# A change to a kernel

A Trainium2 kernel in raw Bass. Each change is traced through the code before it is run; then its result is given, and at the end why.

## The inputs

From the reference program:

~~~python
kernel_name = 'mk_rec_standalone_d1_rec_r8_8636de'
_drawn_inputs = setup_inputs
def setup_inputs(seed: int=0):
    np.random.seed(seed)
    _w = jnp.asarray
    def _rec_inputs():
        import jax
        import jax.numpy as jnp
        _rk = jax.random.key(seed)
        r_bottom_output = -0.000185639 + 0.999941 * jax.random.normal(jax.random.fold_in(_rk, 1), (2048, 27, 128), jnp.float32)
        return r_bottom_output
    r_bottom_output = _rec_inputs()
    def _L0_rec_setup():
        import jax, jax.numpy as jnp
        import numpy as np
        BATCH, NUM_INPUTS, EMB = (4096, 27, 128)
        TOP_SIZES = [1024, 1024, 512, 256, 1]
        INPUT_DIMS = NUM_INPUTS * (NUM_INPUTS - 1) // 2 + EMB + 1
        _TRIL_R, _TRIL_C = np.tril_indices(NUM_INPUTS, k=-1)
        key = jax.random.key(seed)
        ks = jax.random.split(key, 12)
        inp = {'bottom_output': jax.random.normal(ks[0], (BATCH, NUM_INPUTS, EMB), jnp.float32)}
        dims = [INPUT_DIMS] + TOP_SIZES
        for i in range(5):
            fan_in, fan_out = (dims[i], dims[i + 1])
            W = jax.random.normal(ks[1 + 2 * i], (fan_out, fan_in), jnp.float32) * np.sqrt(2.0 / (fan_in + fan_out))
            b = jax.random.normal(ks[2 + 2 * i], (fan_out,), jnp.float32) * np.sqrt(1.0 / fan_out)
            if i == 0:
                W = W.at[:, -1].set(0.0)
            inp[f'W{i}'] = W
            inp[f'b{i}'] = b
        return inp
    _L0_rec_all = _L0_rec_setup()
    _L0_rec_in = {k: v for k, v in _L0_rec_all.items() if k in ('W0', 'b0', 'W1', 'b1', 'W2', 'b2', 'W3', 'b3', 'W4', 'b4')}
    del _L0_rec_all
    return {'r_bottom_output': r_bottom_output, 'L0_rec_W0': _L0_rec_in['W0'], 'L0_rec_b0': _L0_rec_in['b0'], 'L0_rec_W1': _L0_rec_in['W1'], 'L0_rec_b1': _L0_rec_in['b1'], 'L0_rec_W2': _L0_rec_in['W2'], 'L0_rec_b2': _L0_rec_in['b2'], 'L0_rec_W3': _L0_rec_in['W3'], 'L0_rec_b3': _L0_rec_in['b3'], 'L0_rec_W4': _L0_rec_in['W4'], 'L0_rec_b4': _L0_rec_in['b4']}
def setup_inputs(seed=0):
    import zlib
    import numpy as np
    out = dict(_drawn_inputs(seed))
    spreads = {}
    factors = {'L0_rec_b0': 8.0, 'L0_rec_b1': 8.0, 'L0_rec_b2': 4.431}
    for name, (base, spread) in spreads.items():
        noise = np.random.default_rng([zlib.crc32(name.encode()), seed]).standard_normal(out[name].shape)
        drawn = base * np.exp(spread * noise) if base else spread * noise
        out[name] = jnp.asarray(drawn.astype(out[name].dtype))
    for name, factor in factors.items():
        out[name] = (out[name] * factor).astype(out[name].dtype)
    return out
~~~

## The kernel

This version passes the check below. Parts that the changes do not touch are left out, as marked.

~~~python
import numpy as np
import concourse.bass as bass
from concourse import mybir
from contextlib import ExitStack
BATCH, INPUTS, EMB = 2048, 27, 128
SIZES = [1024, 1024, 512, 256]
P = 128
CHUNK = 512
CHUNKS = BATCH // CHUNK
SUB = 128
SUBS = CHUNK // SUB
GROUP = 4
QUAD = P // GROUP
SLICE_GROUPS = 8
HALF_GROUPS = SLICE_GROUPS // 2
SCOLS = SLICE_GROUPS * GROUP * INPUTS
EVEN = INPUTS + INPUTS % 2
GCOLS = GROUP * EVEN
USED = (GROUP - 1) * QUAD + INPUTS
BANK = 512
SLICES_SUB = SUB // (GROUP * SLICE_GROUPS)
SLICES = SUBS * SLICES_SUB
HALVES = 2 * SLICES
SQUARES = ((1, 12), (2, 6), (4, 3))
CORNERS = (8, 3)
ENDS = INPUTS - 25
DIAG = QUAD + 1
PAIR_SLOTS = sum(n * side * side for n, side in SQUARES + (CORNERS,)) + INPUTS * ENDS
PAIR_OPS = len(SQUARES) + 2
PAIR_TILES = 3
PAIRS_TILE = PAIR_SLOTS // PAIR_TILES
assert PAIR_SLOTS == PAIR_TILES * PAIRS_TILE and PAIRS_TILE < P
KT0 = 1 + PAIR_TILES
ZERO_ROW = PAIRS_TILE
XSLOTS = 4
KT1, KT2, KT3 = SIZES[0] // P, SIZES[1] // P, SIZES[2] // P
MT0, MT1, MT2, MT3 = (s // P for s in SIZES)
TILES = MT0 + MT1 + MT2 + MT3
LOAD = 1024
W0_LOADS = KT0
W2_LOADS = KT2 * SIZES[2] // LOAD
assert SIZES[0] == KT1 * P == KT3 * SIZES[3] == LOAD and MT1 % 2 == 0 and SLICES % XSLOTS == 0
def slot_pairs():
    slots = []
    for n, side in SQUARES:
        slots += [(2 * side * b + i, 2 * side * b + side + 1 + j)
                  for b in range(n) for i in range(side) for j in range(side)]
    n, side = CORNERS
    slots += [(side * b + i, side * b + 1 + j) for b in range(n) for i in range(side) for j in range(side)]
    slots += [(i, INPUTS - ENDS + j) for i in range(INPUTS) for j in range(ENDS)]
    return slots
# ... lines 52 to 63 left out
def rec_program(nc, x_t, x0_t, w0, w1, w2, w3, w4, biases, b4, out):
    f32, f32r = mybir.dt.float32, mybir.dt.float32r
    ALU = mybir.AluOpType
    ACT = mybir.ActivationFunctionType
    ctx = ExitStack()
    with ctx:
        def sb(name, shape, dt=f32):
            return ctx.enter_context(nc.sbuf_tensor(name, shape, dt))
        def sem(name):
            return ctx.enter_context(nc.semaphore(name))
        with nc.sbuf_tensor("w0raw", [P, KT0, SIZES[0]], f32) as w0raw, \
                nc.sbuf_tensor("w2raw", [P, KT2 * SIZES[2]], f32) as w2raw, \
                nc.sbuf_tensor("w3raw", [P, KT3 * SIZES[3]], f32) as w3raw:
# ... lines 77 to 82 left out
        w1_parts = nc.dram_tensor("w1_parts", [MT1, P, 2, KT1 * P], f32, kind="Internal").ap()
# ... lines 84 to 88 left out
        ident = sb("ident", [P, P])
        xraw = sb("xraw", [P, XSLOTS, SCOLS])
        with nc.sbuf_tensor("xpad", [P, 2 * XSLOTS, SLICE_GROUPS * GROUP, QUAD], f32) as xpad:
            pass
        xs = sb("xs", [P, XSLOTS, 2, SLICE_GROUPS * GROUP, QUAD], f32r)
        x0raw = sb("x0raw", [P, CHUNK])
        grams2 = sb("grams2", [P, 2, SLICE_GROUPS, 2, INPUTS])
        grams = sb("grams", [P, SUB // GROUP, INPUTS])
        turned = sb("turned", [P, INPUTS, QUAD])
        pairs = sb("pairs", [P, PAIR_TILES * PAIRS_TILE])
        featH, featL = sb("featH", [P, KT0, CHUNK], f32r), sb("featL", [P, KT0, CHUNK], f32r)
        h1h, h1l = sb("h1h", [P, MT0, CHUNK], f32r), sb("h1l", [P, MT0, CHUNK], f32r)
        h2h, h2l = sb("h2h", [P, 2, CHUNK], f32r), sb("h2l", [P, 2, CHUNK], f32r)
        act_out = sb("act_out", [P, 2, CHUNK])
        y = stage[0:1, :, :].rearrange("o a b -> o (a b)")
        H3 = MT0 - MT2
        work = ctx.enter_context(nc.psum_tensor("work", [P, 2, BANK], f32))
        acc = ctx.enter_context(nc.psum_tensor("acc", [P, 4, BANK], f32))
        gps = ctx.enter_context(nc.psum_tensor("gps", [P, 2, BANK], f32))
        small_in = sem("small_in")
        w0_in = [sem(f"w0_in{n}") for n in range(W0_LOADS)]
        w2_in, w3_in = [sem(f"w2_in{n}") for n in range(W2_LOADS)], sem("w3_in")
        w_in = [sem(f"w_in{i}") for i in range(2)]
        x_in = [sem(f"x_in{i}") for i in range(XSLOTS)]
        x0_in = sem("x0_in")
        ident_zero, ident_done, zero_done = sem("ident_zero"), sem("ident_done"), sem("zero_done")
        table_in = sem("table_in")
        xpads_zero, pads_done = sem("xpads_zero"), sem("pads_done")
        w0_hi, w0_done = sem("w0_hi"), sem("w0_done")
        w1_hi, w1_done = sem("w1_hi"), sem("w1_done")
        w2_hi, w2_done = sem("w2_hi"), sem("w2_done")
        w3_hi, w3_done = sem("w3_hi"), sem("w3_done")
        w1_kept = [sem(f"w1_kept{i}") for i in range(2)]
        w1_in = [sem(f"w1_in{i}") for i in range(2)]
        w4_hi, w4_done = sem("w4_hi"), sem("w4_done")
        xpad_done = sem("xpad_done")
        xh_done, xl_done = sem("xh_done"), sem("xl_done")
        gram_done, grams_out, half_sums = sem("gram_done"), sem("grams_out"), sem("half_sums")
        turned_done, pairs_done = sem("turned_done"), sem("pairs_done")
        pairs_t, pairs_hi, pairs_lo = sem("pairs_t"), sem("pairs_hi"), sem("pairs_lo")
        dense_hi, dense_done = sem("dense_hi"), sem("dense_done")
        left_done, left_relu = sem("left_done"), sem("left_relu")
        left_hi, left_split = sem("left_hi"), sem("left_split")
        tile_done, relu_done = sem("tile_done"), sem("relu_done")
        hi_done, split_done = sem("hi_done"), sem("split_done")
        logits_done, y_done, out_done = sem("logits_done"), sem("y_done"), sem("out_done")
        def ge(eng, s, value):
            if not (isinstance(value, int) and value <= 0):
                eng.wait_ge(s, value)
        def at_first(c):
            return isinstance(c, int) and c == 0
        def by_sample(buf, p):
            return buf[:, p % XSLOTS, :].rearrange("p (b n) -> p b n", n=INPUTS)
        def w0_piece(buf, n):
            width = SIZES[0] // W0_LOADS
            return buf[:, :, n * width:(n + 1) * width]
        def w2_part(buf, n):
            return buf[:, n * LOAD:(n + 1) * LOAD]
        def parts(g, p):
            return SLICES * (g - 1) + p + 1
        def kept(m):
            return 16 * (m // 2 + 1)
        def refilled(c, m):
            return 16 * (MT1 // 2 * (c - 1) + m // 2 + 1)
        EARLY = 2
        def nth(c, layer, m, more=True):
            if layer == 0 and m < EARLY:
                return m if at_first(c) else TILES * c + (m - EARLY if m == 0 else m)
            first = {0: 0, 1: MT0, 2: MT0 + MT1, 3: MT0 + MT1 + MT2 + (1 if more else 0)}
            return TILES * c + first[layer] + m
        def slot(layer, m, more=True):
            return nth(0, layer, m, more) % 2 if (layer, m) != (0, 1) else 1
        L0_STEPS = KT0 * (MT0 - EARLY)
        L1_STEPS = KT1 * MT1
        STEPS = L0_STEPS + L1_STEPS + MT2 * KT2
        TURN_BEHIND = 10
        def plan(starts, gap, last):
            half_at, turn_at, step = {}, {}, None
            for h in range(HALVES):
                step = starts[h] if h < len(starts) else step + 3
                sub, behind = divmod(h - 1 - TURN_BEHIND, 2 * SLICES_SUB)
                if behind == 0 and sub >= 0:
                    turn_at[step] = sub
                    step += gap
                half_at[step] = h
            turn_at[last] = SUBS - 1
            assert sorted(turn_at.values()) == list(range(SUBS)) and max(half_at) < last < STEPS
            return half_at, turn_at
        plans = [plan([3, 8, 13, 18, 23], 2, STEPS - 2)] + [plan([1], 3, STEPS - 6)] * (CHUNKS - 2) + [({}, {})]
        def before(c, step):
            half_at, turn_at = plans[c]
            return (sum(x < step for x in half_at), sum(x < step for x in turn_at))
        LEFT, RIGHT = slice(0, CHUNK // 2), slice(CHUNK // 2, CHUNK)
        SMALL_AFTER = 9
        W0_AFTER = [5, 7, 8, 10]
        W0_HI_AFTER = [4, 7, 9, 11]
        W4_AT = 12
        WARM = 15
        TRANSPOSE_AT = SLICES_SUB + 2
        LAST_TURN = 4
        def columns(c):
            return RIGHT if at_first(c) else slice(0, CHUNK)
        AHEAD = XSLOTS - 1
        def loads_at(m):
            return range(2 * m + 2 * XSLOTS + 2, min(2 * m + 2 * XSLOTS + 4, SLICES))
        def pair_bank(first):
            return acc[:, 2, :] if first else gps[:, 0, :]
        def first_banks(p):
            banks = gps[:, :, :], acc[:, 0:2, :], work[:, :, :]
            return banks[p % 3]
        def banks_used(p):
            return p - 3
        def first_grams(s):
            return grams2[:, :, :, :, :].rearrange("p a g t n -> p (a g t) n") if s % 2 else grams[:, :, :]
        block = ctx.enter_context(nc.Block())
        W1_AT = {38: 2, 50: 3, 62: 4, 74: 5, 86: 6, 98: 7}
        W2_AT = {34: 0, 54: 1, 78: 2, 102: 3}
        W3_AT = 106
        assert all(L0_STEPS + KT1 + (KT1 + MT2) * (m - 2) < at < L0_STEPS + KT1 + (KT1 + MT2) * (m - 1) - MT2
                   for at, m in W1_AT.items())
        def interleave(c, on_half, on_turn, on_tile, after_tile, on_step=lambda step: None):
            half_at, turn_at = plans[c]
            step = 0
            def passed(steps):
                nonlocal step
                for step in range(step, step + steps):
                    if step in half_at:
                        on_half(half_at[step])
                    if step in turn_at:
                        on_turn(turn_at[step])
                    on_step(step)
                step += 1
            for m in range(EARLY, MT0):
                passed(KT0)
                on_tile(0, m)
            for m in range(MT1):
                passed(KT1)
                on_tile(1, m)
                if m:
                    passed(MT2)
                after_tile(m)
            passed(MT2)
        @block.sync
        def _(sp):
            def load_x(g, p):
                n = SLICES * g + p
                if isinstance(g, int) and n < SLICES + XSLOTS:
                    ge(sp, xpad_done, n - XSLOTS + 1)
                elif p < XSLOTS:
                    sp.wait_ge(gram_done, 2 * (n - XSLOTS + 1))
                else:
                    sp.wait_ge(xl_done, parts(g, p - XSLOTS))
                sp.dma_start(xraw[:, p % XSLOTS, :], x_t[n, :, :]).then_inc(x_in[p % XSLOTS], 16)
            def load_x0(g):
                ge(sp, dense_done, g)
                sp.dma_start(x0raw[:, :], x0_t[g, :, :]).then_inc(x0_in, 16)
            def load_w1(m):
                if m >= 2:
                    sp.wait_ge(w1_done, m - 1)
                sp.dma_start(stage[:, m % 2, :], w1[m, :, :]).then_inc(w_in[m % 2], 16)
            def keep_w1(m):
                sp.wait_ge(w1_done, m + 1)
                sp.dma_start(w1_parts[m, :, :, :], w1s[:, m % 2, :, :].bitcast(f32)).then_inc(w1_kept[m % 2], 16)
            def refill_w1(c, m):
                sp.wait_ge(w1_kept[m % 2], kept(m))
                sp.wait_ge(tile_done, nth(c, 1, m - 2) + 1 if m >= 2 else nth(c - 1, 1, MT1 - 2 + m) + 1)
                sp.dma_start(w1s[:, m % 2, :, :].bitcast(f32), w1_parts[m, :, :, :]).then_inc(w1_in[m % 2], 16)
            for p in range(SLICES):
                load_x(0, p)
                if p == SMALL_AFTER:
                    sp.dma_start(bias[:, :], biases).then_inc(small_in, 16)
                    sp.dma_start(w4raw[:, :, :], w4).then_inc(small_in, 16)
                    sp.dma_start(bias4[:, :], b4.to_broadcast([P, 1])).then_inc(small_in, 16)
                if p in W0_AFTER:
                    n = W0_AFTER.index(p)
                    sp.dma_start(w0_piece(w0raw, n), w0_piece(w0.rearrange("k p m -> p k m"), n)).then_inc(w0_in[n], 16)
                if p == W0_AFTER[0] + 1:
                    load_x0(0)
            for p in range(2):
                load_x(1, p)
            for m in range(2):
                load_w1(m)
            for p in range(2, XSLOTS):
                load_x(1, p)
            for n in range(W2_LOADS):
                sp.dma_start(w2_part(w2raw, n), w2[n, :, :]).then_inc(w2_in[n], 16)
            sp.dma_start(w3raw[:, :], w3).then_inc(w3_in, 16)
            load_x0(1)
            def body(c):
                more, later = c + 1 < CHUNKS, c + 2 < CHUNKS
                for m in range(2 if c else 0):
                    refill_w1(c, m)
                if c == 0:
                    x_before_keep = {0: (4, 5), 1: (6, 7, 8), 2: (9, 10), 3: (11, 12), 4: (13, 14), 5: (15,)}
                elif more:
                    for p in range(XSLOTS, 2 * XSLOTS + 2):
                        load_x(c + 1, p)
                for m in range(MT1):
                    if c == 0:
                        for p in x_before_keep.get(m, ()):
                            load_x(c + 1, p)
                        keep_w1(m)
                        if m + 2 < MT1:
                            load_w1(m + 2)
                    else:
                        if m + 2 < MT1:
                            refill_w1(c, m + 2)
                        for p in loads_at(m) if more else []:
                            load_x(c + 1, p)
                    if later and m == 3:
                        load_x0(c + 2)
                if later:
                    for p in range(XSLOTS):
                        load_x(c + 2, p)
            for c in range(CHUNKS):
                body(c)
            sp.wait_ge(y_done, CHUNKS)
            sp.dma_start(out.rearrange("(o p) t -> o (p t)", o=1), y[:, :]).then_inc(out_done, 16)
            sp.wait_ge(out_done, 16)
        @block.gpsimd
        def _(pool):
            pool.memset(ident[:, :], 0.0).then_inc(ident_zero, 1)
            pool.wait_ge(ident_zero, 1)
            pool.affine_select(out=ident[:, :], in_=ident[:, :], compare_op=ALU.not_equal, fill=1.0, base=0,
                               pattern=[[-1, P]], channel_multiplier=1).then_inc(ident_done, 1)
        @block.scalar
        def _(act):
            def grams_from_psum(g, h):
                n = HALVES * g + h
                act.wait_ge(gram_done, n + 1)
                if h % 2 == 0 and h >= 4:
                    act.wait_ge(half_sums, SLICES * (g - 1) + h // 2 - 1)
                at = h % 2 * HALF_GROUPS
                for q in range(GROUP):
                    rows = slice(q * QUAD, min((q + 1) * QUAD, USED))
                    src = gps[rows].rearrange("p b (g w) -> p (b g) w", w=2 * P)[:, :, 0:2 * GCOLS]
                    src = src.rearrange("p g (t c) -> p g t c", c=GCOLS)
                    last = act.activation(grams2[rows, h // 2 % 2, at:at + HALF_GROUPS, :, :],
                                          src[:, :, :, q * EVEN:q * EVEN + INPUTS], ACT.Copy)
                last.then_inc(grams_out, 1)
            def first_from_psum(p):
                act.wait_ge(gram_done, 2 * (p + 1))
# ... lines 331 to 334 left out
                for q in range(GROUP):
# ... lines 336 to 339 left out
                    last = act.activation(dst, src[:, :, :, q * INPUTS:(q + 1) * INPUTS], ACT.Copy)
                last.then_inc(grams_out, 2)
            def pairs_hi_part(g, s, first=False):
                act.wait_ge(pairs_t, SUBS * g + s + 1)
                dst = featH[0:PAIRS_TILE, 1:KT0, s * SUB:(s + 1) * SUB]
                src = pair_bank(first)[0:PAIRS_TILE, 0:PAIR_TILES * SUB].rearrange("p (t b) -> p t b", b=SUB)
                act.activation(dst, src, ACT.Copy).then_inc(pairs_hi, 1)
            def relu(c, layer, m, bank, more=True):
                n, row = nth(c, layer, m, more), [0, MT0, MT0 + MT1, MT0 + MT1 + MT2][layer] + m
                act.wait_ge(tile_done, n + 1)
                ge(act, split_done, n - 1)
                cols = columns(c) if layer == 0 else slice(0, CHUNK)
                act.activation(act_out[:, slot(layer, m, more), cols], bank[:, cols], ACT.Relu,
                               bias=bias[:, row:row + 1]).then_inc(relu_done, 1)
            def relu_left(m):
                act.wait_ge(left_done, m + 1)
                ge(act, left_split, m - 1)
                act.activation(act_out[:, m % 2, LEFT], work[:, m % 2, LEFT], ACT.Relu, bias=bias[:, m:m + 1])\
                   .then_inc(left_relu, 1)
            def w0_hi_part(n):
                act.wait_ge(w0_in[n], 16)
                act.activation(w0_piece(w0h, n), w0_piece(w0raw, n), ACT.Copy).then_inc(w0_hi, 1)
            def w2_hi_part(n):
                act.wait_ge(w2_in[n], 16)
                act.activation(w2_part(w2h, n), w2_part(w2raw, n), ACT.Copy).then_inc(w2_hi, 1)
            def w3_hi_part():
                act.wait_ge(w3_in, 16)
                act.activation(w3h[:, :], w3raw[:, :], ACT.Copy).then_inc(w3_hi, 1)
            def w1_hi_part(m):
                act.wait_ge(w_in[m % 2], kept(m))
                if m >= 2:
                    act.wait_ge(tile_done, nth(0, 1, m - 2) + 1)
                    act.wait_ge(w1_kept[m % 2], kept(m - 2))
                act.activation(w1s[:, m % 2, 0, :], stage[:, m % 2, :], ACT.Copy).then_inc(w1_hi, 1)
# ... lines 374 to 377 left out
            for p in range(SLICES):
                first_from_psum(p)
                if p >= TRANSPOSE_AT and (p - TRANSPOSE_AT) % SLICES_SUB == 0:
                    pairs_hi_part(0, (p - TRANSPOSE_AT) // SLICES_SUB, True)
                if p in W0_HI_AFTER:
                    w0_hi_part(W0_HI_AFTER.index(p))
                if p == W4_AT:
                    act.wait_ge(small_in, 48)
                    act.activation(w4s[:, :, 0:1], w4raw[:, :, :], ACT.Copy).then_inc(w4_hi, 1)
            for m in range(MT0):
                if m == LAST_TURN:
                    pairs_hi_part(0, SUBS - 1, True)
                relu_left(m)
                if m in (3, 5):
                    w1_hi_part(m // 2 - 1)
            def body(c, more):
                def on_half(h):
                    if more:
                        grams_from_psum(c + 1, h)
                def on_turn(s):
                    if more:
                        pairs_hi_part(c + 1, s)
                def on_tile(layer, m):
                    relu(c, layer, m, work[:, m % 2, :])
                def after_tile(m):
                    pass
                def on_step(step):
                    if c == 0 and step in W1_AT:
                        w1_hi_part(W1_AT[step])
                    if c == 0 and step in W2_AT:
                        w2_hi_part(W2_AT[step])
                    if c == 0 and step == W3_AT:
                        w3_hi_part()
                interleave(c, on_half, on_turn, on_tile, after_tile, on_step)
                for m in range(MT2):
                    relu(c, 2, m, acc[:, m, :])
                if more:
                    relu(c + 1, 0, 0, work[:, 0, :])
                for m in range(MT3):
                    relu(c, 3, m, acc[:, m, :], more)
                if more:
                    relu(c + 1, 0, 1, work[:, 1, :])
            for m in range(EARLY):
                relu(0, 0, m, work[:, m, :])
            for c in range(CHUNKS):
                body(c, c + 1 < CHUNKS)
        @block.vector
        def _(dve):
            for i in range(XSLOTS):
                dve.memset(xpad[:, 2 * i:2 * i + 2, :, INPUTS:], 0.0).then_inc(xpads_zero, 1)
            def input_parts(g, p):
                n = SLICES * g + p
                hi, lo = xs[:, p % XSLOTS, 0, :, 0:INPUTS], xs[:, p % XSLOTS, 1, :, 0:INPUTS]
                dve.wait_ge(x_in[p % XSLOTS], 16 * (SLICES // XSLOTS * g + p // XSLOTS + 1))
                ge(dve, gram_done, 2 * (n - XSLOTS + 1))
                dve.tensor_copy(hi, by_sample(xraw, p)).then_inc(xh_done, 1)
                dve.wait_ge(xh_done, parts(g, p))
                dve.tensor_tensor(lo, by_sample(xraw, p), hi.bitcast(f32), ALU.subtract).then_inc(xl_done, 1)
            def dense_parts(g):
                dve.wait_ge(x0_in, 16 * (g + 1))
                dve.tensor_copy(featH[:, 0, :], x0raw[:, :]).then_inc(dense_hi, 1)
                dve.wait_ge(dense_hi, g + 1)
                dve.tensor_tensor(featL[:, 0, :], x0raw[:, :], featH[:, 0, :].bitcast(f32), ALU.subtract)\
                   .then_inc(dense_done, 1)
            def half_sum(g, p):
                n = SLICES * g + p
                dve.wait_ge(grams_out, 2 * (n + 1))
                ge(dve, turned_done, SUBS * g + p // SLICES_SUB)
                at = p % SLICES_SUB * SLICE_GROUPS
                dve.scalar_tensor_tensor(out=grams[0:USED, at:at + SLICE_GROUPS, :],
                                         in0=grams2[0:USED, p % 2, :, 0, :], scalar=0.5,
                                         in1=grams2[0:USED, p % 2, :, 1, :], op0=ALU.mult, op1=ALU.add)\
                   .then_inc(half_sums, 1)
            def rectangles():
                v = turned[:, 0, 0:1]
                def both(at, col, blocks, apart, rows, cols):
                    size = blocks * rows * cols
                    dst = pairs[:, at:at + size].rearrange("p (b i j) -> p b i j", i=rows, j=cols)
                    direct = bass.AP(v.tensor, v.offset + col,
                                     [v.ap[0], (apart * DIAG, blocks), (QUAD, rows), (1, cols)])
                    across = bass.AP(v.tensor, v.offset + col * QUAD,
                                     [v.ap[0], (apart * DIAG, blocks), (1, rows), (QUAD, cols)])
                    return dst, direct, across
# ... lines 461 to 467 left out
                yield both(at, INPUTS - ENDS, 1, 0, INPUTS, ENDS)
            def first_pairs(s):
                dve.wait_ge(grams_out, 2 * SLICES_SUB * (s + 1))
                ge(dve, pairs_done, PAIR_OPS * s)
                dve.transpose(turned[:, :, :], first_grams(s).rearrange("p g m -> p m g")).then_inc(turned_done, 1)
                dve.wait_ge(turned_done, s + 1)
                ge(dve, pairs_t, s)
                for dst, one, _ in rectangles():
                    dve.tensor_copy(dst, one).then_inc(pairs_done, 1)
            def pair_products(g, s):
                n = SUBS * g + s
                dve.wait_ge(half_sums, SLICES_SUB * (n + 1 - SUBS))
                dve.wait_ge(pairs_done, PAIR_OPS * n)
                dve.transpose(turned[:, :, :], grams[:, :, :].rearrange("p g m -> p m g")).then_inc(turned_done, 1)
                dve.wait_ge(turned_done, n + 1)
                dve.wait_ge(pairs_t, n)
                for dst, one, other in rectangles():
                    dve.tensor_tensor(dst, one, other, ALU.add).then_inc(pairs_done, 1)
            def half_point(g, h):
                p = h // 2
                if h % 2 == 0:
                    ahead = AHEAD if g > 1 else AHEAD - 1
                    if p + ahead < SLICES:
                        input_parts(g, p + ahead)
                else:
                    half_sum(g, p)
                    if p % SLICES_SUB == SLICES_SUB - 1:
                        pair_products(g, p // SLICES_SUB)
            def pairs_lo_part(g, s, first=False):
                dve.wait_ge(pairs_hi, SUBS * g + s + 1)
                at = slice(s * SUB, (s + 1) * SUB)
                src = pair_bank(first)[0:PAIRS_TILE, 0:PAIR_TILES * SUB].rearrange("p (t b) -> p t b", b=SUB)
                dve.tensor_tensor(featL[0:PAIRS_TILE, 1:KT0, at], src, featH[0:PAIRS_TILE, 1:KT0, at].bitcast(f32),
                                  ALU.subtract).then_inc(pairs_lo, 1)
            def split(c, layer, m, hi, lo, more=True):
                n, cols = nth(c, layer, m, more), columns(c) if layer == 0 else slice(0, CHUNK)
                full, hi, lo = act_out[:, slot(layer, m, more), cols], hi[:, cols], lo[:, cols]
                dve.wait_ge(relu_done, n + 1)
                dve.tensor_copy(hi, full).then_inc(hi_done, 1)
                dve.wait_ge(hi_done, n + 1)
                dve.tensor_tensor(lo, full, hi.bitcast(f32), ALU.subtract).then_inc(split_done, 1)
            def answers(c):
                dve.wait_ge(logits_done, c + 1)
                dst = y[:, :].rearrange("o (p t) -> o t p", t=CHUNKS * SUBS)[:, c * SUBS:(c + 1) * SUBS, :]
                dve.tensor_scalar(dst, acc[0:1, 3, :].rearrange("o (s p) -> o s p", p=SUB), bias4[0:1, 0:1], None,
                                  ALU.add).then_inc(y_done, 1)
            def split_left(m):
                full, hi, lo = act_out[:, m % 2, LEFT], h1h[:, m, LEFT], h1l[:, m, LEFT]
                dve.wait_ge(left_relu, m + 1)
                dve.tensor_copy(hi, full).then_inc(left_hi, 1)
                dve.wait_ge(left_hi, m + 1)
                dve.tensor_tensor(lo, full, hi.bitcast(f32), ALU.subtract).then_inc(left_split, 1)
            def w0_lo_part(n):
                dve.wait_ge(w0_hi, n + 1)
                dve.tensor_tensor(w0_piece(w0l, n), w0_piece(w0raw, n), w0_piece(w0h, n).bitcast(f32),
                                  ALU.subtract).then_inc(w0_done, 1)
            def w1_lo_part(m):
                dve.wait_ge(w1_hi, m + 1)
                dve.tensor_tensor(w1s[:, m % 2, 1, :], stage[:, m % 2, :], w1s[:, m % 2, 0, :].bitcast(f32),
                                  ALU.subtract).then_inc(w1_done, 1)
            def w2_lo_part(n):
                dve.wait_ge(w2_hi, n + 1)
                dve.tensor_tensor(w2_part(w2l, n), w2_part(w2raw, n), w2_part(w2h, n).bitcast(f32), ALU.subtract)\
                   .then_inc(w2_done, 1)
            def w3_lo_part():
                dve.wait_ge(w3_hi, 1)
                dve.tensor_tensor(w3l[:, :], w3raw[:, :], w3h[:, :].bitcast(f32), ALU.subtract).then_inc(w3_done, 1)
            def zero_pads(i):
                dve.wait_ge(gram_done, 2 * (SLICES - 2 * (XSLOTS - 1 - i)))
                dve.memset(xs[:, i, :, :, INPUTS:].bitcast(f32), 0.0).then_inc(pads_done, 1)
            def pad_input(p):
                dve.wait_ge(x_in[p % XSLOTS], 16 * (p // XSLOTS + 1))
                ge(dve, gram_done, 2 * (p - 2 * XSLOTS + 1))
                dve.tensor_copy(xpad[:, p % (2 * XSLOTS), :, 0:INPUTS], by_sample(xraw, p)).then_inc(xpad_done, 1)
            dve.memset(featH[:, KT0 - 1, :].bitcast(f32), 0.0).then_inc(zero_done, 1)
            dve.memset(featL[:, KT0 - 1, :].bitcast(f32), 0.0).then_inc(zero_done, 1)
            dve.wait_ge(zero_done, 2)
            dve.wait_ge(xpads_zero, XSLOTS)
            for p in range(8):
                pad_input(p)
            first_pairs(0)
            for p in range(8, 10):
                pad_input(p)
            w0_lo_part(0)
            pad_input(10)
            pairs_lo_part(0, 0, True)
            pad_input(11)
            first_pairs(1)
            pad_input(12)
            dense_parts(0)
            w0_lo_part(1)
            pad_input(13)
            pairs_lo_part(0, 1, True)
            pad_input(14)
            w0_lo_part(2)
            pad_input(15)
            first_pairs(2)
            w0_lo_part(3)
            dve.wait_ge(w4_hi, 1)
            dve.tensor_tensor(w4s[:, :, 1:2], w4raw[:, :, :], w4s[:, :, 0:1].bitcast(f32), ALU.subtract)\
               .then_inc(w4_done, 1)
            zero_pads(0)
            input_parts(1, 0)
            pairs_lo_part(0, 2, True)
            first_pairs(3)
            split_left(0)
            split_left(1)
            zero_pads(1)
            input_parts(1, 1)
            split_left(2)
            split_left(3)
            pairs_lo_part(0, 3, True)
            split_left(4)
            split_left(5)
            w1_lo_part(0)
            split_left(6)
            split_left(7)
            for i in range(2, XSLOTS):
                zero_pads(i)
            def body(c, more):
                def on_half(h):
                    if more:
                        half_point(c + 1, h)
                def on_turn(s):
                    if more:
                        pairs_lo_part(c + 1, s)
                def on_tile(layer, m):
                    if layer == 0:
                        split(c, 0, m, h1h[:, m, :], h1l[:, m, :])
                        if c and m == EARLY + 1:
                            answers(c - 1)
                        if c == 0 and m == MT0 - 1:
                            w1_lo_part(1)
                    else:
                        split(c, 1, m, h2h[:, m % 2, :], h2l[:, m % 2, :])
                def after_tile(m):
                    if more and m == 2:
                        dense_parts(c + 1)
                def on_step(step):
                    if c == 0 and step in W1_AT:
                        w1_lo_part(W1_AT[step])
                    if c == 0 and step in W2_AT:
                        w2_lo_part(W2_AT[step])
                    if c == 0 and step == W3_AT:
                        w3_lo_part()
                interleave(c, on_half, on_turn, on_tile, after_tile, on_step)
                for m in range(MT2):
                    split(c, 2, m, h1h[:, H3 + m, :], h1l[:, H3 + m, :])
                if more:
                    split(c + 1, 0, 0, h1h[:, 0, :], h1l[:, 0, :])
                later = c + 2 < CHUNKS
                if later:
                    input_parts(c + 2, 0)
                for m in range(MT3):
                    split(c, 3, m, h2h[:, m, :], h2l[:, m, :], more)
                if later:
                    input_parts(c + 2, 1)
                if more:
                    split(c + 1, 0, 1, h1h[:, 1, :], h1l[:, 1, :])
                if later:
                    input_parts(c + 2, 2)
                if not more:
                    answers(c)
# ... lines 631 to 635 left out
        def _(pe):
            def product(dst, wh, wl, ah, al, start, stop):
                pe.matmul(dst, wl, ah, start=start, stop=False)
                pe.matmul(dst, wh, ah, start=False, stop=False)
                return pe.matmul(dst, wh, al, start=False, stop=stop)
            def first_gram(p):
                pe.wait_ge(xpad_done, p + 1)
                ge(pe, grams_out, 2 * (banks_used(p) + 1))
                for k in range(SLICE_GROUPS):
                    four = xpad[:, p % (2 * XSLOTS), k * GROUP:(k + 1) * GROUP, :]
                    at = k % HALF_GROUPS * GROUP * INPUTS
                    last = pe.matmul(first_banks(p)[:, k // HALF_GROUPS, at:at + GROUP * INPUTS],
                                     four.rearrange("p b n -> p (b n)"), four[:, :, 0:INPUTS], start=True, stop=True)
                last.then_inc(gram_done, 2)
            def gram_half(g, h, turned_before):
                n, p = HALVES * g + h, h // 2
                pe.wait_ge(xl_done, parts(g, p))
                pe.wait_ge(grams_out, n)
                pe.wait_ge(pairs_lo, SUBS * g + turned_before)
                for j in range(HALF_GROUPS):
                    k = h % 2 * HALF_GROUPS + j
                    four = slice(k * GROUP, (k + 1) * GROUP)
                    last = pe.matmul(gps[0:USED, j // 2, j % 2 * 2 * P:j % 2 * 2 * P + 2 * GCOLS],
                                     xs[:, p % XSLOTS, 0, four, :].rearrange("p b n -> p (b n)")[:, 0:USED],
                                     xs[:, p % XSLOTS, :, four, 0:EVEN], start=True, stop=True)
                last.then_inc(gram_done, 1)
            def transpose_pairs(g, s, halves_before, first=False):
                pe.wait_ge(pairs_done, PAIR_OPS * (SUBS * g + s + 1))
                if first:
                    ge(pe, pairs_lo, s)
                else:
                    pe.wait_ge(grams_out, HALVES * g + halves_before)
                for t in range(PAIR_TILES):
                    last = pe.transpose(pair_bank(first)[0:PAIRS_TILE, t * SUB:(t + 1) * SUB],
                                        pairs[:, t * PAIRS_TILE:(t + 1) * PAIRS_TILE], ident[:, :])
                last.then_inc(pairs_t, 1)
            def layer0_products(m, samples, after_step=lambda: None):
                cols = slice(m * P, (m + 1) * P)
                for k in range(KT0):
                    rows = slice(0, P if k == 0 else PAIRS_TILE if k < KT0 - 1 else ZERO_ROW + 1)
                    last = product(work[:, m % 2, samples], w0h[rows, k, cols], w0l[rows, k, cols],
                                   featH[rows, k, samples], featL[rows, k, samples], k == 0, k == KT0 - 1)
                    if k < KT0 - 1:
                        after_step()
                return last
            def layer0_left(m):
                if m == 0:
                    pe.wait_ge(grams_out, 2 * (SLICES - 1))
                    pe.wait_ge(dense_done, 1)
                    pe.wait_ge(pairs_lo, SUBS // 2)
                if m % (MT0 // W0_LOADS) == 0:
                    pe.wait_ge(w0_done, m // (MT0 // W0_LOADS) + 1)
                ge(pe, left_relu, m - 1)
                layer0_products(m, LEFT).then_inc(left_done, 1)
            def layer0(c, m, after_step=lambda: None):
                if m == 0:
                    pe.wait_ge(dense_done, c + 1)
                    pe.wait_ge(pairs_lo, SUBS * (c + 1))
                if at_first(c) and m < EARLY:
                    pe.wait_ge(left_relu, MT0 - 1 + m)
                if m >= EARLY:
                    pe.wait_ge(relu_done, nth(c, 0, m) - 1)
                layer0_products(m, columns(c), after_step).then_inc(tile_done, 1)
            def layer1(c, m, k):
# ... lines 700 to 712 left out
                if k == KT1 - 1:
                    last.then_inc(tile_done, 1)
            def layer2(c, k, after_step):
                pe.wait_ge(split_done, nth(c, 1, k) + 1)
                if c == 0 and k % 2 == 0:
                    pe.wait_ge(w2_done, k // 2 + 1)
                for m in range(MT2):
# ... lines 720 to 722 left out
                    if k == KT2 - 1:
                        last.then_inc(tile_done, 1)
                    after_step()
            def layer3(c, m):
                for k in range(KT3):
                    if m == 0:
                        pe.wait_ge(split_done, nth(c, 2, k) + 1)
                    cols = slice(k * SIZES[3] + m * P, k * SIZES[3] + (m + 1) * P)
                    last = product(acc[:, m, :], w3h[:, cols], w3l[:, cols], h1h[:, H3 + k, :], h1l[:, H3 + k, :],
                                   k == 0, k == KT3 - 1)
                last.then_inc(tile_done, 1)
            def layer4(c, more):
                pe.wait_ge(w4_done, 1)
                for k in range(MT3):
                    n, whole = nth(c, 3, k, more), acc[0:1, 3, :]
                    pe.wait_ge(hi_done, n + 1)
                    pe.matmul(whole, w4s[:, k, 1:2], h2h[:, k, :], start=k == 0, stop=False)
                    pe.matmul(whole, w4s[:, k, 0:1], h2h[:, k, :], start=False, stop=False)
                    pe.wait_ge(split_done, n + 1)
                    last = pe.matmul(whole, w4s[:, k, 0:1], h2l[:, k, :], start=False, stop=k == MT3 - 1)
                last.then_inc(logits_done, 1)
            pe.wait_ge(ident_done, 1)
            for _ in range(WARM):
                pe.transpose(acc[:, 3, 0:P], ident[:, :], ident[:, :])
            for p in range(SLICES):
                first_gram(p)
                if p >= TRANSPOSE_AT and (p - TRANSPOSE_AT) % SLICES_SUB == 0:
                    transpose_pairs(0, (p - TRANSPOSE_AT) // SLICES_SUB, 0, True)
            for m in range(MT0):
                if m == LAST_TURN:
                    transpose_pairs(0, SUBS - 1, 0, True)
                layer0_left(m)
            for m in range(EARLY):
                layer0(0, m)
            def body(c, more):
                half_at, turn_at = plans[c]
                step = 0
                def after_step():
                    nonlocal step
                    if more and step in half_at:
                        gram_half(c + 1, half_at[step], before(c, step)[1])
                    if more and step in turn_at:
                        transpose_pairs(c + 1, turn_at[step], before(c, step)[0])
                    step += 1
                if c == 0:
                    pe.wait_ge(pads_done, XSLOTS)
                for m in range(EARLY, MT0):
                    layer0(c, m, after_step)
                    after_step()
                    if c and m == EARLY:
                        layer4(c - 1, True)
                for m in range(MT1):
                    for k in range(KT1):
                        layer1(c, m, k)
                        after_step()
                    if m:
                        layer2(c, m - 1, after_step)
                layer2(c, KT2 - 1, after_step)
                if more:
                    layer0(c + 1, 0)
                if c == 0:
                    pe.wait_ge(w3_done, 1)
                for m in range(MT3):
                    layer3(c, m)
                if more:
                    layer0(c + 1, 1)
                else:
                    layer4(c, False)
            for c in range(CHUNKS):
                body(c, c + 1 < CHUNKS)
def kernel(**inputs):
# ... lines 794 to 796 left out
    W = [np.ascontiguousarray(inputs[f"L0_rec_W{i}"]) for i in range(5)]
    b = [np.ascontiguousarray(inputs[f"L0_rec_b{i}"]) for i in range(5)]
    xs = x.reshape(GROUP, QUAD, CHUNKS * SUBS, INPUTS, EMB)
    x_t = xs.transpose(2, 1, 0, 3, 4).reshape(CHUNKS * SLICES, SLICE_GROUPS * GROUP * INPUTS, EMB).transpose(0, 2, 1)
# ... lines 801 to 811 left out
    def given(name, a):
        arrays[name] = np.ascontiguousarray(a)
        return nc.dram_tensor(name, arrays[name].shape, mybir.dt.from_np(a.dtype), kind="ExternalInput").ap()
    args = [given("x_t", x_t), given("x0_t", x0_t), given("w0_t", w0), given("w1_t", w1), given("w2_t", w2),
            given("w3_t", w3), given("w4_t", w4), given("biases", biases), given("b4", b[4].reshape(1, 1))]
    out = nc.dram_tensor("out_0", (BATCH, 1), mybir.dt.float32, kind="ExternalOutput").ap()
# ... lines 818 to 821 left out
~~~

## The check

Each version is built for the chip and then run in the instruction-level simulator with its race detector on. The run must end, and the outputs must be finite and agree with the reference within bounds. A version can fail by a data race, a semaphore race, a deadlock, NaN or inf, wrong values, a read of memory that it has not written, or a refusal by the build. The simulator fills memory that was never written with NaN and refuses most reads of bytes that still belong to an earlier tile.

## Change 1, to the kernel above

~~~diff
--- before.py
+++ after.py
@@ -33,6 +33,7 @@
 KT0 = 1 + PAIR_TILES
 ZERO_ROW = PAIRS_TILE
 XSLOTS = 4
+FIRST_SLOTS = 2 * XSLOTS
 KT1, KT2, KT3 = SIZES[0] // P, SIZES[1] // P, SIZES[2] // P
 MT0, MT1, MT2, MT3 = (s // P for s in SIZES)
 TILES = MT0 + MT1 + MT2 + MT3
@@ -97,6 +98,8 @@
         turned = sb("turned", [P, INPUTS, QUAD])
         pairs = sb("pairs", [P, PAIR_TILES * PAIRS_TILE])
         featH, featL = sb("featH", [P, KT0, CHUNK], f32r), sb("featL", [P, KT0, CHUNK], f32r)
+        with nc.sbuf_tensor("xfirst", [P, FIRST_SLOTS, SCOLS], f32) as xfirst:
+            pass
         h1h, h1l = sb("h1h", [P, MT0, CHUNK], f32r), sb("h1l", [P, MT0, CHUNK], f32r)
         h2h, h2l = sb("h2h", [P, 2, CHUNK], f32r), sb("h2l", [P, 2, CHUNK], f32r)
         act_out = sb("act_out", [P, 2, CHUNK])
@@ -110,6 +113,7 @@
         w2_in, w3_in = [sem(f"w2_in{n}") for n in range(W2_LOADS)], sem("w3_in")
         w_in = [sem(f"w_in{i}") for i in range(2)]
         x_in = [sem(f"x_in{i}") for i in range(XSLOTS)]
+        x_first = [sem(f"x_first{i}") for i in range(XSLOTS + FIRST_SLOTS)]
         x0_in = sem("x0_in")
         ident_zero, ident_done, zero_done = sem("ident_zero"), sem("ident_done"), sem("zero_done")
         table_in = sem("table_in")
@@ -139,6 +143,12 @@
             return isinstance(c, int) and c == 0
         def by_sample(buf, p):
             return buf[:, p % XSLOTS, :].rearrange("p (b n) -> p b n", n=INPUTS)
+        def first_slot(p):
+            if XSLOTS <= p < XSLOTS + FIRST_SLOTS:
+                return xfirst[:, p - XSLOTS, :]
+            return xraw[:, p % XSLOTS, :]
+        def loads_of_slot(g, p):
+            return SLICES // XSLOTS * (g - 1) + 1 + p // XSLOTS + 1
         def w0_piece(buf, n):
             width = SIZES[0] // W0_LOADS
             return buf[:, :, n * width:(n + 1) * width]
@@ -161,12 +171,11 @@
         L0_STEPS = KT0 * (MT0 - EARLY)
         L1_STEPS = KT1 * MT1
         STEPS = L0_STEPS + L1_STEPS + MT2 * KT2
-        TURN_BEHIND = 10
-        def plan(starts, gap, last):
+        def plan(first, starts, turn_behind, gap, last):
             half_at, turn_at, step = {}, {}, None
-            for h in range(HALVES):
-                step = starts[h] if h < len(starts) else step + 3
-                sub, behind = divmod(h - 1 - TURN_BEHIND, 2 * SLICES_SUB)
+            for h in range(first, HALVES):
+                step = starts[h - first] if h - first < len(starts) else step + 3
+                sub, behind = divmod(h - 1 - turn_behind, 2 * SLICES_SUB)
                 if behind == 0 and sub >= 0:
                     turn_at[step] = sub
                     step += gap
@@ -174,14 +183,14 @@
             turn_at[last] = SUBS - 1
             assert sorted(turn_at.values()) == list(range(SUBS)) and max(half_at) < last < STEPS
             return half_at, turn_at
-        plans = [plan([3, 8, 13, 18, 23], 2, STEPS - 2)] + [plan([1], 3, STEPS - 6)] * (CHUNKS - 2) + [({}, {})]
+        plans = [plan(1, [2, 7, 12, 17, 22], 11, 2, STEPS - 4)] + [plan(0, [1], 10, 3, STEPS - 6)] * (CHUNKS - 2) + [({}, {})]
         def before(c, step):
             half_at, turn_at = plans[c]
-            return (sum(x < step for x in half_at), sum(x < step for x in turn_at))
+            return HALVES - len(half_at) + sum(x < step for x in half_at), sum(x < step for x in turn_at)
         LEFT, RIGHT = slice(0, CHUNK // 2), slice(CHUNK // 2, CHUNK)
         SMALL_AFTER = 9
-        W0_AFTER = [5, 7, 8, 10]
-        W0_HI_AFTER = [4, 7, 9, 11]
+        W0_AFTER = [9, 11, 12, 14]
+        W0_HI_AFTER = [8, 10, 12, 14]
         W4_AT = 12
         WARM = 15
         TRANSPOSE_AT = SLICES_SUB + 2
@@ -201,9 +210,9 @@
         def first_grams(s):
             return grams2[:, :, :, :, :].rearrange("p a g t n -> p (a g t) n") if s % 2 else grams[:, :, :]
         block = ctx.enter_context(nc.Block())
-        W1_AT = {38: 2, 50: 3, 62: 4, 74: 5, 86: 6, 98: 7}
-        W2_AT = {34: 0, 54: 1, 78: 2, 102: 3}
-        W3_AT = 106
+        W1_AT = {36: 2, 47: 3, 62: 4, 72: 5, 86: 6, 98: 7}
+        W2_AT = {33: 0, 58: 1, 77: 2, 103: 3}
+        DENSE_AT, W3_AT = 112, 114
         assert all(L0_STEPS + KT1 + (KT1 + MT2) * (m - 2) < at < L0_STEPS + KT1 + (KT1 + MT2) * (m - 1) - MT2
                    for at, m in W1_AT.items())
         def interleave(c, on_half, on_turn, on_tile, after_tile, on_step=lambda step: None):
@@ -232,8 +241,13 @@
         def _(sp):
             def load_x(g, p):
                 n = SLICES * g + p
-                if isinstance(g, int) and n < SLICES + XSLOTS:
-                    ge(sp, xpad_done, n - XSLOTS + 1)
+                if n < XSLOTS + FIRST_SLOTS:
+                    sp.dma_start(first_slot(p), x_t[n, :, :]).then_inc(x_first[p], 16)
+                    return
+                if n < SLICES:
+                    sp.wait_ge(xpad_done, n - XSLOTS - FIRST_SLOTS + 1)
+                elif n < SLICES + XSLOTS:
+                    sp.wait_ge(xpad_done, n - XSLOTS + 1)
                 elif p < XSLOTS:
                     sp.wait_ge(gram_done, 2 * (n - XSLOTS + 1))
                 else:
@@ -262,7 +276,7 @@
                 if p in W0_AFTER:
                     n = W0_AFTER.index(p)
                     sp.dma_start(w0_piece(w0raw, n), w0_piece(w0.rearrange("k p m -> p k m"), n)).then_inc(w0_in[n], 16)
-                if p == W0_AFTER[0] + 1:
+                if p == W0_AFTER[0] - 1:
                     load_x0(0)
             for p in range(2):
                 load_x(1, p)
@@ -390,6 +404,7 @@
                 relu_left(m)
                 if m in (3, 5):
                     w1_hi_part(m // 2 - 1)
+            grams_from_psum(1, 0)
             def body(c, more):
                 def on_half(h):
                     if more:
@@ -428,7 +443,7 @@
             def input_parts(g, p):
                 n = SLICES * g + p
                 hi, lo = xs[:, p % XSLOTS, 0, :, 0:INPUTS], xs[:, p % XSLOTS, 1, :, 0:INPUTS]
-                dve.wait_ge(x_in[p % XSLOTS], 16 * (SLICES // XSLOTS * g + p // XSLOTS + 1))
+                dve.wait_ge(x_in[p % XSLOTS], 16 * loads_of_slot(g, p))
                 ge(dve, gram_done, 2 * (n - XSLOTS + 1))
                 dve.tensor_copy(hi, by_sample(xraw, p)).then_inc(xh_done, 1)
                 dve.wait_ge(xh_done, parts(g, p))
@@ -536,53 +551,52 @@
                 dve.wait_ge(gram_done, 2 * (SLICES - 2 * (XSLOTS - 1 - i)))
                 dve.memset(xs[:, i, :, :, INPUTS:].bitcast(f32), 0.0).then_inc(pads_done, 1)
             def pad_input(p):
-                dve.wait_ge(x_in[p % XSLOTS], 16 * (p // XSLOTS + 1))
+                dve.wait_ge(x_first[p] if p < XSLOTS + FIRST_SLOTS else x_in[p % XSLOTS], 16)
                 ge(dve, gram_done, 2 * (p - 2 * XSLOTS + 1))
-                dve.tensor_copy(xpad[:, p % (2 * XSLOTS), :, 0:INPUTS], by_sample(xraw, p)).then_inc(xpad_done, 1)
+                dve.tensor_copy(xpad[:, p % (2 * XSLOTS), :, 0:INPUTS], first_slot(p).rearrange("p (b n) -> p b n", n=INPUTS)).then_inc(xpad_done, 1)
             dve.memset(featH[:, KT0 - 1, :].bitcast(f32), 0.0).then_inc(zero_done, 1)
             dve.memset(featL[:, KT0 - 1, :].bitcast(f32), 0.0).then_inc(zero_done, 1)
             dve.wait_ge(zero_done, 2)
             dve.wait_ge(xpads_zero, XSLOTS)
-            for p in range(8):
+            for p in range(9):
                 pad_input(p)
             first_pairs(0)
-            for p in range(8, 10):
-                pad_input(p)
-            w0_lo_part(0)
+            pad_input(9)
             pad_input(10)
             pairs_lo_part(0, 0, True)
             pad_input(11)
             first_pairs(1)
             pad_input(12)
-            dense_parts(0)
-            w0_lo_part(1)
             pad_input(13)
+            w0_lo_part(0)
             pairs_lo_part(0, 1, True)
             pad_input(14)
+            w0_lo_part(1)
+            first_pairs(2)
+            pad_input(15)
+            dense_parts(0)
             w0_lo_part(2)
-            pad_input(15)
-            first_pairs(2)
+            pairs_lo_part(0, 2, True)
+            zero_pads(0)
             w0_lo_part(3)
             dve.wait_ge(w4_hi, 1)
             dve.tensor_tensor(w4s[:, :, 1:2], w4raw[:, :, :], w4s[:, :, 0:1].bitcast(f32), ALU.subtract)\
                .then_inc(w4_done, 1)
-            zero_pads(0)
+            split_left(0)
+            first_pairs(3)
+            split_left(1)
             input_parts(1, 0)
-            pairs_lo_part(0, 2, True)
-            first_pairs(3)
-            split_left(0)
-            split_left(1)
-            zero_pads(1)
-            input_parts(1, 1)
             split_left(2)
             split_left(3)
             pairs_lo_part(0, 3, True)
             split_left(4)
+            input_parts(1, 1)
             split_left(5)
             w1_lo_part(0)
             split_left(6)
             split_left(7)
-            for i in range(2, XSLOTS):
+            half_point(1, 0)
+            for i in range(1, XSLOTS):
                 zero_pads(i)
             def body(c, more):
                 def on_half(h):
@@ -601,13 +615,15 @@
                     else:
                         split(c, 1, m, h2h[:, m % 2, :], h2l[:, m % 2, :])
                 def after_tile(m):
-                    if more and m == 2:
+                    if more and c and m == 2:
                         dense_parts(c + 1)
                 def on_step(step):
                     if c == 0 and step in W1_AT:
                         w1_lo_part(W1_AT[step])
                     if c == 0 and step in W2_AT:
                         w2_lo_part(W2_AT[step])
+                    if c == 0 and step == DENSE_AT:
+                        dense_parts(1)
                     if c == 0 and step == W3_AT:
                         w3_lo_part()
                 interleave(c, on_half, on_turn, on_tile, after_tile, on_step)
@@ -651,7 +667,8 @@
                 n, p = HALVES * g + h, h // 2
                 pe.wait_ge(xl_done, parts(g, p))
                 pe.wait_ge(grams_out, n)
-                pe.wait_ge(pairs_lo, SUBS * g + turned_before)
+                if g > 1 or turned_before:
+                    pe.wait_ge(pairs_lo, SUBS * g + turned_before)
                 for j in range(HALF_GROUPS):
                     k = h % 2 * HALF_GROUPS + j
                     four = slice(k * GROUP, (k + 1) * GROUP)
@@ -752,6 +769,8 @@
                 if m == LAST_TURN:
                     transpose_pairs(0, SUBS - 1, 0, True)
                 layer0_left(m)
+            pe.wait_ge(pads_done, 1)
+            gram_half(1, 0, 0)
             for m in range(EARLY):
                 layer0(0, m)
             def body(c, more):
~~~

### Trace

1. The diff in order.
 - `FIRST_SLOTS = 8`, and `xfirst` [128, 8, 864], opened and closed just before `h1h`, `h1l`.
 - 12 semaphores `x_first`; helpers `first_slot` and `loads_of_slot`.
 - `plan` gains `first` and `turn_behind`; chunk 0's plan starts at h=1; `before` adds the missing halves.
 - `W0_AFTER`, `W0_HI_AFTER`, `W1_AT`, `W2_AT` get new numbers; `DENSE_AT = 112`, `W3_AT = 114`.
 - SP: `load_x` puts slices 0..11 on `x_first`; `load_x0(0)` moves to p == 8.
 - ACT: `grams_from_psum(1, 0)` follows the `relu_left` loop.
 - DVE: new `x_in` counts, reordered prologue, `half_point(1, 0)` there, and `dense_parts(1)` moved from `after_tile(2)` to step 112.
 - PE: `gram_half(1, 0, 0)` before `layer0(0, 0)`, and the `pairs_lo` wait dropped for g=1 with no turn.

2. `xfirst` takes 8*864*4 = 27648 bytes per partition; `h1h` plus `h1l` take 2*8*512*4 = 32768. If the closed space is taken up again by those two, are the reads finished before `split_left` writes? `pad_input(4..11)` increments `xpad_done`; `first_gram` waits for `xpad_done, p + 1`; PE then reaches `layer0_left(0)`, ACT `relu_left(0)`, and `split_left(0)` waits on `left_relu`. That chain orders read before write. Each load is the only user of its `x_first[p]`, and `pad_input` waits for 16. No peak space is added beyond the later pair.

3. `xraw` now holds n=0..3, then 12..15, then 16 onward. Load n=12 waits `xpad_done` 1, so slot 0 has been copied; n=15 waits 4. Load n=16 waits 13, after `pad_input(12)`. Slot 0 of `x_in` gets 16 from n=12 and 32 from n=16. `loads_of_slot(1, 0)` = 0+1+0+1 = 2, so 32; `loads_of_slot(2, 0)` = 6, matching 1+4+1 loads. The counts agree, with one load in flight per semaphore.

4. The early gram: `gram_half(1, 0, 0)` waits `xl_done` 1, `grams_out` 32 and `pads_done` 1. Slices 0..15 are out of PSUM at 32, slot 0's pads are zeroed first, and `input_parts(1, 0)` has written hi and lo. Can the dropped `pairs_lo` wait expose `gps`? With `first=True`, `pair_bank` is `acc[:, 2, :]`, not `gps`. Could ACT overwrite `grams2` before `first_pairs(3)` reads it? PE passed `transpose_pairs(0, 3, ...)`, which waits `pairs_done` 20, earlier in its stream. Both close.

5. `xs` over `xpad`: `zero_pads(0)` waits `gram_done` 20, so slices 8 and 9, the last users of xpad slots 0 and 1, are finished. `input_parts(1, 2)` waits 30 and needs 28. `zero_pads(3)` waits 32. All are covered.

6. Prologue progress. `w0_lo_part(0)` needs ACT past p=8 and the piece issued at SP p=9; SP has no wait there. `pairs_lo_part(0, 1, True)` needs slice 10, padded already. `w0_lo_part(3)` needs ACT p=14; pads through 15 are done by then. `split_left(0)` needs `dense_done` 1, `w0_done` 1 and `grams_out` 30; all precede it. `first_pairs(3)` comes after `split_left(0)` but before `pairs_lo_part(0, 3, True)`, and PE asks for it only at m=4. The prologue runs through. `first_from_psum` is partly left out, so its inner waits are not judged.

7. The plan for chunk 0: STEPS = 24+64+32 = 120. Halves h=1..5 sit at 2, 7, 12, 17, 22; h=6 at 25; h=11 at 40. At h=12 the turn of sub 0 is step 43 and the half is at 45. h=20: turn 69, half 71. h=22 is at 77. h=28: turn 95, half 97; h=31 at 106; last turn 116. The assertion holds. `W1_AT` for m=2: 32 < 36 < 40; m=5: 68 < 72 < 76; m=7: 92 < 98 < 100. These build.

8. `dense_parts(1)` moved to step 112. Who waits for its `dense_done`? SP's `load_x0(g)` begins `ge(sp, dense_done, g)`. `load_x0(1)` wants 1, which the prologue gives. In `body(0)`, `if later and m == 3: load_x0(c + 2)` calls `load_x0(2)` and waits for `dense_done >= 2`. `later` is 0+2 < 4, true. The only increment is in `dense_parts`, so value 2 needs `dense_parts(1)`, now at DVE step 112. No hunk moves the SP call. Does DVE reach 112 without SP's later commands?

9. SP's order in `body(0)`: m=0 loads x 4, 5; m=1 loads 6, 7, 8; m=2 loads 9, 10; m=3 loads 11, 12, then `keep_w1(3)`, `load_w1(5)`, then the blocked `load_x0(2)`. Only at m=4 come x 13, 14, `keep_w1(4)` and `load_w1(6)`. SP does reach m=3: x 12 waits `xl_done` parts(1, 8) = 9, done at h=12, step 45; `keep_w1(3)` waits `w1_done` 4, step 47.

10. DVE at step 77 runs `half_point(1, 22)`: p = 11, `ahead` = 2, hence `input_parts(1, 13)`. It waits `x_in[1]` for 16*(0+1+3+1) = 80. Slot 1's loads are n=13, 17, 21, 25, giving 64; the fifth is x 13 of chunk 1, behind `load_x0(2)` on SP. DVE therefore stops at step 77 and never gets to 112. SP waits on DVE and DVE on SP. ACT would also stop at step 86 for `load_w1(6)`, but step 77 is earlier.

11. Could DVE skip past the wait? Its instructions are one stream; the Trainium skill gives VectorE a strict FIFO queue ("TensorE: Matmul & The Clock Gate"). The old place, `after_tile(2)`, came after steps 48..59 and 60..63 at most, before h=22, so SP was released in time; that is what the move removed.

12. Forecast: the buffers, counts and early gram close. The cycle between SP's `load_x0(2)` on `dense_done` 2 and DVE's `input_parts(1, 13)` on `x_in[1]` 80 is fixed by program order, holds on every schedule, and should leave the run deadlocked in chunk 0 before any output.

Verdict before the run: it deadlocks (chance of passing: 3 in 100).

### Result

The version deadlocked.

~~~text
DeadlockException: Deadlock detected!
simulate(): machine quiescent with 17 timeline(s) still parked — deadlock:
  Core 0: SP waits for DVE, DVE waits for SP.
  Core 0: SP is stuck at I-132 (DMACopy, kernel.py:258): dense_done (Sem161) is 1 and must be >= 2. DVE I-1688 (TensorTensor, kernel.py:455) would add 1, but comes 47 instructions after I-1614, where DVE is stuck; 2 more instructions would add to it.
  Core 0: DVE is stuck at I-1614 (EventSemaphore, just before kernel.py:448): x_in1 (Sem113) is 64 and must be >= 80. SP I-134 (DMACopy, kernel.py:255) would add 16, but comes 1 instruction after I-132, where SP is stuck; 8 more instructions would add to it.
  Core 0: PL is stuck at I-5255 (EventSemaphore, just after kernel.py:326): barrier_Pool_Activation_PE_DVE_SP_gather (Sem96) is 0 and must be >= 4. ACT I-5246 (Drain, just after kernel.py:366) would add 1, but c
~~~

## Trying a fix

Steps 8 to 10 found it: SP's `load_x0(2)` needs `dense_done` 2 from step 112, while DVE at step 77 needs `x_in1` 80 from x 13, behind that load. The repair delays the load for chunk 0 and keeps `DENSE_AT`.

~~~diff
--- before.py
+++ after.py
@@ -310,5 +310,5 @@
                         for p in loads_at(m) if more else []:
                             load_x(c + 1, p)
-                    if later and m == 3:
+                    if later and m == (3 if c else MT1 - 1):
                         load_x0(c + 2)
                 if later:
~~~

At m=7 in chunk 0, SP has already issued x 13 to 15 and every `w1` load and keep. DVE can reach step 112 without a later SP command, and `load_x0(2)` still waits for the old `x0raw` reads. Chunk 1's first x loads queue behind it but are wanted only after the interleave. Later chunks keep m=3. The remaining risk is a hidden race over the reused space or in the rescheduled splits after step 77. Chance of passing: 87 in 100.

The patched version passed the check.

The run confirms that moving chunk 0's `load_x0(2)` cures the cycle without dropping a wait; the patched version was not run on a chip. It gives up that load's place at `m == 3`. The four slice loads at the end of `body(0)` stood behind it before as well, but it now waits for step 112. The phrase "Chunk 1's first x loads" in the text above the patched run is false: they belong to chunk 2, `load_x(c + 2, p)` with c = 0. By the printed code the load could also go after those four (not run).

## Why change 1 failed

Each engine's stream stops at its unmet wait, so a wait may not stand in front of work that its own increment needs. The rule comes from the code and the message. In the kernel before the change, `dense_parts(1)` ran after step 55, and that place released SP in time.

A chip would hang as well (not run): the waits are unsatisfiable in program order, the first cause of hangs the Trainium skill lists under "Debugging Trainium Hangs".

The trace in hindsight. The verdict was right, and steps 8 to 10 decided it.

Step 11 is false in "after steps 48..59 and 60..63 at most". In chunk 0, layer 0 takes steps 0..23, m=0 takes 24..31, and m=1 takes 32..39 and 40..43. Then m=2 takes 44..51 and 52..55, so `after_tile(2)` follows step 55. The conclusion holds, since 55 is before 77.

Step 6 leaves the inner waits of `first_from_psum`, partly left out, unjudged. The first result shows the DVE prologue completing, because DVE stopped in chunk 0. The patched version keeps the `xfirst` overlap and the early gram of steps 2 to 5, and it passes the check.

To carry over. When a change moves a semaphore's increment later in one engine's stream, find every wait on other engines that needs that increment, and check that nothing queued behind such a wait is needed, directly or through a third engine, by the engine that gives the increment before it reaches the new place.
